# A change to a kernel

A Trainium2 kernel in raw Bass. Each change is traced through the code before it is run; then its result is given, and at the end why.

## The inputs

The reference program's inputs, by name, type and shape:

~~~text
x: float32 [8, 512, 32, 32]
L0_conv_Wq: float32 [512, 512]
L0_conv_bq: float32 [512]
L0_conv_Wk: float32 [512, 512]
L0_conv_bk: float32 [512]
L0_conv_Wv: float32 [512, 512]
L0_conv_bv: float32 [512]
L1_conv_weight: float32 [512, 512, 3, 3]
L1_conv_bias: float32 [512]
L1_conv_mask_weight: float32 [512]
L1_conv_filter: float32 [512, 1]
~~~

## The kernel

This version passes the check below. Parts that the changes do not touch are left out, as marked.

~~~python
from contextlib import ExitStack
import numpy as np
import concourse.bass as bass
from concourse import mybir
F32 = mybir.dt.float32
F16 = mybir.dt.float16
I32 = mybir.dt.int32
ALU = mybir.AluOpType
ACT = mybir.ActivationFunctionType
AX = mybir.AxisListType
P = 128
B, C, HW = 8, 512, 32
S = HW * HW
NC = C // P
HALF = 512
TOK = 128
# ... lines 17 to 20 left out
HPI = S // TOK
HPH = HALF // TOK
GRP = 16
WSCALE = 256.0
# ... lines 25 to 34 left out
PAIRS = B // 2
K8 = 2 * NC
PW = HW + 2
TJ = HW // 4
BLK = PW * (TJ + 1)
RK = 4 * BLK
NPOS = 6
U_AT = (0, 2, 3, 4, 5, 1)
VN = K8 * PW * TJ
B_Q, B_K, B_CONV, B_MASKW, B_FILT = 0, 4, 8, 12, 16
class Count:
# ... lines 46 to 52 left out
    def value(self):
        return self.n if self.i is None else self.i * self.per + self.n
# ... lines 55 to 60 left out
def ring_items(u, nxt, prev, v_units, stat):
# ... lines 62 to 67 left out
    if u in stat:
        at["d"].append(("stat", stat.index(u)))
    if prev and u == 2:
        at["d"].append(("den", 0))
    if prev == "direct":
        at["d"] = [x for x in at["d"] if x[0] != "den"]
    return at
# ... lines 75 to 99 stand in the diff
    x1 = nc.dram_tensor("x1_scratch", (B, C, S), F32, kind="Internal").ap()
    u_dram = nc.dram_tensor("u_scratch", (P, NPOS * 2, UQ * UC), F16, kind="Internal").ap()
    u_unit = u_dram.rearrange("p a (q n) -> q p a n", n=UC)
    x1_pair = x1.rearrange("(g i) (c p) s -> g c p i s", p=P, i=2)
# ... lines 104 to 107 left out
    with top:
        def sem(name):
            return top.enter_context(nc.semaphore(name))
# ... lines 111 to 113 left out
        prm = sb(top, "prm", [P, 20], F32)
# ... lines 115 to 136 left out
        s1 = {n: sem(n) for n in (
            "w_loaded0", "w_loaded1", "w_hi_done", "w_split", "x_loaded", "x_first0", "x_first1", "x_first2",
            "x_first3", "xr_loaded0", "xr_loaded1", "kb_clear", "fixed_set", "xn_ready", "xn_hi", "xn_split",
            "qk_ready", "qk_out", "qk_full", "qk_split", "qk_moved", "ring_full", "ring_free",
# ... lines 141 to 143 left out
        def statistics(dve, signal, step, cols):
            def chain(ins):
                ins.then_inc(signal, 1)
                step.n += 1
# ... lines 148 to 173 left out
        S2_MOM, S2_AGG, S2_DEV, S2_STEPS = stat_steps(K8)
        def root(signal, end, cols):
# ... lines 176 to 179 left out
            g.tensor_tensor(rs, v, fixed[:, 0, 0:cols], ALU.pow).then_inc(signal, 1)
# ... lines 181 to 185 left out
            g.tensor_tensor(t, t, fixed[:, 0, 0:cols], ALU.mult).then_inc(signal, 1)
            g.wait_ge(signal, done + 4)
            g.tensor_tensor(t, t, fixed[:, 1, 0:cols], ALU.add).then_inc(signal, 1)
# ... lines 189 to 191 left out
            g.tensor_tensor(nb, gmv[:, 0:cols, 0], rs, ALU.mult).then_inc(signal, 1)
            g.wait_ge(signal, done + 7)
            g.tensor_tensor(nb, nb, fixed[:, 2, 0:cols], ALU.mult).then_inc(signal, 1)
# ... lines 195 to 203 left out
        xn32 = sb(st1, "xn32", [P, HALF], F32)
# ... lines 205 to 209 left out
        qk32 = sb(st1, "qk32", [P, 2, HALF], F32)
        val, xr, k_a, q_a, k_b, q_b = ([] for _ in range(6))
        for half in range(2):
# ... lines 213 to 216 left out
            own = [(val, "val", [P, HPH, C], F32), (xr, "xr", [P, NC, HALF], F32)] + [
                (v, name, [P, SEG, HALF], F16) for v, name in ((k_a, "k_a"), (q_a, "q_a"), (k_b, "k_b"), (q_b, "q_b"))]
            for v, name, shape, dt in own if half == 0 else own[2:] + own[:2]:
# ... lines 220 to 231 left out
        PER_RING = HPI * (16 + 1 + 1) + 2 * HPH + 2
        def tokens(s):
            return s // HPH, slice((s % HPH) * TOK, (s % HPH + 1) * TOK)
        st1.close()
        st2 = top.enter_context(ExitStack())
        tile2 = [sb(st2, f"tile2_{n}", [P, 2, S], F32) for n in range(2)]
        r_mem = sb(st2, "r_mem", [P, K8 * RK + TJ + 1], F32)
        tab_mem = sb(st2, "tab_mem", [P, 2, K8, 4 * (TJ + 1)], F32)
# ... lines 240 to 248 left out
        m_sum = sb(st2, "m_sum", [P, 512], F32)
        m_dif = sb(st2, "m_dif", [P, 512], F32)
        y = sb(st2, "y", [P, NC, 4, 512], F32)
# ... lines 252 to 258 stand in the diff
        r_flat = r_mem[:, 0:K8 * RK].rearrange("p (q k n) -> p k q n", k=K8, q=4)
        r_row, r_left = (r_mem[:, lo:lo + K8 * RK].rearrange("p (r w) -> p r w", w=TJ + 1) for lo in (0, TJ))
        r_blk = r_mem[:, 0:K8 * RK].rearrange("p (b n) -> p b n", n=BLK)
        QR = K8 * PW
        d_of = [r_left[:, 3 * QR - 1:4 * QR - 1, 0:TJ]] + [r_row[:, q * QR:(q + 1) * QR, 0:TJ] for q in range(4)] \
            + [r_row[:, 0:QR, 1:TJ + 1]]
# ... lines 265 to 268 left out
        def v_rows(v):
            return v.rearrange("p (r w) -> p r w", w=TJ)
        s2 = {n: sem(n) for n in (
            "u_loaded0", "u_loaded1", "u_loaded2", "u_loaded3", "u_used", "tile_in0", "tile_in1", "stat2_step",
            "tile_summed", "sum2_full", "sum2_free", "pad_clear", "mask_step", "tables", "r_normed", "mask_out", "mask_used",
            "relu_done", "v_step", "v_made", "v_cast", "v_split", "conv_full", "free0", "free1", "y_step",
            "final_done", "res_in0", "res_in1", "y_stored0", "y_stored1", "tile_stored0", "tile_stored1")}
        def bank_at(pos, co):
            return bank[4 * (pos % 2) + co]
        def free_sem(pos):
            return s2[f"free{pos % 2}"]
        def freed(pair, pos, co):
# ... lines 281 to 285 left out
        def _(sp):
# ... lines 287 to 290 left out
            sp.dma_start(prm[:], chan).then_inc(s_const, 16)
# ... lines 292 to 299 left out
            def move_qk(which, t, half, first=False):
# ... lines 301 to 306 left out
                for e in range(2):
                    src = slice(e * D, (e + 1) * D)
                    for dst, p0 in hi_to:
                        sp.dma_start(dst[half][p0:p0 + D, e::2, :], qk_hi[src, which]).then_inc(s1["qk_moved"], 16)
                    dst, p0 = lo_to
                    sp.dma_start(dst[half][p0:p0 + D, e::2, :], qk_lo[src, which]).then_inc(s1["qk_moved"], 16)
# ... lines 313 to 337 left out
            def load_x(img, n):
# ... lines 339 to 341 left out
                    sp.wait_ge(s_stat, img * STAT_STEPS + NC * n)
                if n == 3:
                    sp.wait_ge(s1["xn_hi"], 8 * img + 4)
# ... lines 345 to 360 stand in the diff
                if n >= NU:
                    m = n - NU
                    if m % 3 == 2:
                        sp.wait_ge(s2["conv_full"], NC * (m // 3 + 1))
# ... lines 365 to 368 left out
            def slot(img, s, prev=True, nxt=True, more=True, ahead=True):
                t = img * 2 + s // HPH
                r = s % HPH
                unit = len(UNIT_SLOTS) * img + (UNIT_SLOTS.index(s) if s in UNIT_SLOTS else 0)
                if s - 1 in UNIT_SLOTS:
                    k = UNIT_SLOTS.index(s - 1)
# ... lines 375 to 377 left out
                if s == 3 and more and ahead:
                    load_x(img + 1, 3)
                if s == 3 and more and not ahead:
                    sp.wait_ge(s1["xn_hi"], 8 * (B - 1) + 4)
# ... lines 382 to 400 stand in the diff
                    move_qk(1, t + 1, 1 - s // HPH)
                if r == 1 and (s < HPH or more):
                    sp.wait_ge(s1["x1_stored"], 16 + 16 * t)
                    if s < HPH:
# ... lines 405 to 407 left out
                    sp.dma_start(xr[1 - s // HPH][:], src).then_inc(s1[f"xr_loaded{1 - s // HPH}"], 16)
                if prev:
                    send_sums(img * HPI + s - 1)
                if s == 0 and ahead:
# ... lines 412 to 416 left out
                if nxt:
                    send_shift(img * HPI + s + 1, (s + 1) % HPI)
# ... lines 419 to 426 stand in the diff
                        store_x1(t - 1, img - 1, 1)
                    else:
# ... lines 429 to 443 left out
            for s in range(1, HPI):
                slot(B - 2, s, ahead=False)
            slot(B - 1, 0, ahead=False)
# ... lines 447 to 454 left out
            sp.wait_ge(s1["scores_full"], 16 * B * HPI)
            sp.wait_ge(s1["x1_stored"], 16 + 16 * 2 * B)
            def load_res(pair, co):
                if pair == PAIRS - 1 and co >= 2:
                    sp.wait_ge(s2["r_normed"], K8 * pair + 2 * (co + 1))
                    sp.dma_start(tile2[co % 2][:], x1_pair[pair, co]).then_inc(s2[f"res_in{co % 2}"], 16)
                    return
                uses = 2 * pair + co // 2
                if uses > 0:
                    sp.wait_ge(s2[f"y_stored{co % 2}"], 16 * uses)
                sp.dma_start(res[co % 2][:], x1_pair[pair, co]).then_inc(s2[f"res_in{co % 2}"], 16)
            def store_out(pair, co):
                sp.wait_ge(s2["final_done"], NC * pair + co + 1)
                if pair == PAIRS - 1 and co >= 2:
                    sp.dma_start(out_pair[pair, co], tile2[co % 2][:]).then_inc(s2[f"tile_stored{co % 2}"], 16)
                else:
                    sp.dma_start(out_pair[pair, co], res[co % 2][:]).then_inc(s2[f"y_stored{co % 2}"], 16)
            for pair in range(PAIRS):
                for pos in range(NPOS):
                    for ky in range(3):
                        n = 3 * (NPOS * pair + pos) + ky + 3
                        if n < 3 * NPOS * PAIRS:
# ... lines 477 to 487 left out
                        if at == (4, 0):
                            load_res(pair, 0)
                            load_res(pair, 1)
                            if pair == PAIRS - 1:
                                load_res(pair, 2)
                                load_res(pair, 3)
                        if pair == 0 and at == (0, 0) or 0 < pair + 1 < PAIRS - 1 and at == (5, 1):
                            nxt = 1 if at == (0, 0) else pair + 2
                            load_tile(nxt, 0)
                            load_tile(nxt, 1)
                        if pair < PAIRS - 1:
                            if at in ((0, 1), (0, 2)):
                                load_tile(pair + 1, 1 + ky)
                            if at == (2, 2):
                                load_tile(pair + 1, 4)
                                load_tile(pair + 1, 5)
            for co in range(NC):
                store_out(PAIRS - 1, co)
            for b in range(2):
                sp.wait_ge(s2[f"y_stored{b}"], 16 * (2 * PAIRS - 1))
                sp.wait_ge(s2[f"tile_stored{b}"], 16)
        @block.tensor
        def _(pe):
# ... lines 511 to 522 left out
            def first_pair_stat(k):
                dst = take()
                pe.wait_ge(s2["stat2_step"], (S2_AGG, S2_DEV)[k])
# ... lines 526 to 595 left out
            def weigh(h, s, kc):
                if kc == 0:
                    pe.wait_ge(s1["pv_out"], h + 1)
                    pe.wait_ge(s1["value_out"], h + 1)
# ... lines 600 to 609 left out
            def slot(img, s, prev=True, nxt=True, more=True):
# ... lines 611 to 614 left out
                for u in range(UNITS):
# ... lines 616 to 632 left out
                    if u == 0 and nxt and r == 3:
                        pe.wait_ge(s1["qk_moved"], 192 * (t + 2))
# ... lines 635 to 659 left out
            pe.wait_ge(s1["qk_moved"], 192)
# ... lines 661 to 678 left out
            def group_sum(pair, k):
                pe.wait_ge(s2["stat2_step"], S2_STEPS * pair + (S2_AGG, S2_DEV)[k])
                pe.wait_ge(free_sem(k), freed(pair - 1, k, NC - 1))
                statistics_sum(pe, bank_at(k, NC - 1), k, K8).then_inc(s2["sum2_full"], 1)
# ... lines 683 to 692 left out
            def bank_wait(pair, pos, co):
# ... lines 694 to 700 left out
                if g == 1 and co == 0:
                    pe.wait_ge(s1["pv_out"], B * HPI + 1)
            for pair in range(PAIRS):
                for pos in range(NPOS):
                    g = NPOS * pair + pos
                    last = g == NPOS * PAIRS - 1
                    pe.wait_ge(s2["v_split"], g + 1)
                    for ky in range(3):
# ... lines 709 to 711 left out
                        for co in range(NC):
# ... lines 713 to 715 left out
                            if ky == 2:
                                mm.then_inc(s2["conv_full"], 1)
# ... lines 718 to 721 left out
                    for co in range(NC) if last else ():
# ... lines 723 to 725 left out
                        mm.then_inc(s2["conv_full"], 1)
        @block.scalar
        def _(act):
            def normed(img, half, c, first=False):
# ... lines 730 to 745 left out
            def qk_evacuate(t, which, j, first=False):
# ... lines 747 to 750 left out
                act.activation(qk32[:, j % 2], src[:], ACT.Identity, bias=prm[:, col:col + 1],
                               scale=1.0 / WSCALE).then_inc(s1["qk_full"], 1)
                if j == 0 and not first:
                    act.wait_ge(s1["qk_moved"], 192 * t)
                act.activation(qk_hi[:, which, j], src[:], ACT.Identity, bias=prm[:, col:col + 1],
                               scale=1.0 / WSCALE).then_inc(s1["qk_out"], 1)
# ... lines 757 to 763 left out
            def evacuate_pv(h):
                act.wait_ge(s1["pv_done"], 8 + 16 * (h + 1))
                act.wait_ge(s1["o_done"], h + 1)
                act.activation(pv_sb[:], pv_bank[:], ACT.Copy).then_inc(s1["pv_out"], 1)
            def unit_first(q):
                act.wait_ge(s1["u_in"], 16 * q + 16)
                act.activation(u_g[:], u_g[:], ACT.Copy, scale=WSCALE).then_inc(s1["u_act"], 1)
# ... lines 771 to 779 left out
            def unit_third(q):
                act.wait_ge(s1["u_out2"], 16 * q + 16)
                act.wait_ge(s1["u_pool"], 9 + 9 * q + 8)
# ... lines 783 to 796 stand in the diff
                if g >= NV:
                    act.wait_ge(s2["conv_full"], NC * (g - NV + 1))
                act.activation(v_ring2[g % NV][:, 0], v32[:], ACT.Copy).then_inc(s2["v_cast"], 1)
            def evacuate_first(pair, pos, co):
                g = NPOS * pair + pos
                act.wait_ge(s2["conv_full"], NC * g + co + 1)
                if pair > 0:
                    act.wait_ge(s2["final_done"], NC * (pair - 1) + co + 1)
                act.activation(y[:, co, pos], bank_at(pos, co)[:], ACT.Copy,
                               scale=(1.0 / 1024, -1.0 / 1536, 0.0, 1.0 / 6144)[pos]).then_inc(free_sem(pos), 1)
            def slot(img, s, prev=True, more=True):
                h = img * HPI + s
                t = img * 2 + s // HPH
                r = s % HPH
                for u in range(UNITS):
# ... lines 812 to 816 left out
                    if r < 2 and u % 2 and (s < HPH or more) and (prev or s):
                        qk_evacuate(t + 1, r, u // 2)
                    if s in (2, 6) and more and u % 2:
                        normed(img + 1, s // HPH, u // 2)
                    if s in UNIT_SLOTS:
                        q = len(UNIT_SLOTS) * img + UNIT_SLOTS.index(s)
# ... lines 823 to 827 left out
                            unit_third(q)
                    if not more:
                        if (s, u) == TAIL_NORM[0]:
# ... lines 831 to 844 stand in the diff
            act.sem_inc(s1["exp_done"], 4)
            act.sem_inc(s1["qk_out"], 1)
            act.sem_inc(s1["pv_out"], 1)
# ... lines 848 to 850 left out
            act.activation(w_hi[:, 1].rearrange("p c n -> p (c n)"), stage[:, 0].rearrange("p c n -> p (c n)"),
                           ACT.Copy, scale=WSCALE).then_inc(s1["w_hi_done"], 1)
            act.wait_ge(s_const, 48)
            for c in range(NC):
                normed(0, 0, c, first=True)
# ... lines 856 to 858 left out
            for c in range(NC):
                normed(0, 1, c, first=True)
# ... lines 861 to 875 left out
            for pair in range(PAIRS):
                more = pair < PAIRS - 1
                g = NPOS * pair
# ... lines 879 to 883 left out
                    evacuate_first(pair, 1, co)
                cast_v(g + 5)
# ... lines 886 to 892 stand in the diff
                if more:
                    for n in range(K8):
# ... lines 895 to 898 left out
        def _(pool):
            def add_tile(h, s, kc):
# ... lines 901 to 904 left out
                nc.gpsimd.tensor_tensor(acc, in0, prob[:, (2 * kc + 1) % 8], ALU.add).then_inc(s1["sum1"], 1)
            def divide(h):
                pool.wait_ge(s1["pv_out"], 1 + h + 1)
                pool.wait_ge(s1["recip_in"], 32 * (h + 1))
                nc.gpsimd.tensor_tensor(den_sb[:], pv_sb[:], den_sb[:], ALU.mult).then_inc(s1["o_done"], 1)
            def residual(h, s):
# ... lines 911 to 913 left out
                nc.gpsimd.tensor_tensor(xr[half][:, :, tok], xr[half][:, :, tok], o_v, ALU.add)\
                    .then_inc(s1["resid_done"], 1)
            def unit_first(q):
# ... lines 917 to 919 left out
                nc.gpsimd.tensor_tensor(u_t[:, 0], u_g[:, 0], u_g[:, 1], ALU.add).then_inc(s1["u_pool"], 1)
                pool.wait_ge(s1["u_pool"], 9 * q + 9 + 2)
                nc.gpsimd.tensor_tensor(u_t[:, 1], u_t[:, 0], u_g[:, 2], ALU.subtract).then_inc(s1["u_pool"], 1)
                nc.gpsimd.tensor_tensor(u_t[:, 0], u_t[:, 0], u_g[:, 2], ALU.add).then_inc(s1["u_pool"], 1)
            def unit_second(q):
# ... lines 925 to 927 left out
                nc.gpsimd.tensor_tensor(u_g[:, 0], u_g[:, 0], u_g[:, 1], ALU.add).then_inc(s1["u_pool"], 1)
                pool.wait_ge(s1["u_pool"], 9 * q + 9 + 6)
                nc.gpsimd.tensor_tensor(u_t[:, 1], u_g[:, 0], u_g[:, 2], ALU.subtract).then_inc(s1["u_pool"], 1)
                nc.gpsimd.tensor_tensor(u_t[:, 0], u_g[:, 0], u_g[:, 2], ALU.add).then_inc(s1["u_pool"], 1)
            def unit_third(q):
                pool.wait_ge(s1["u_act"], 6 * q + 6)
                nc.gpsimd.tensor_tensor(u_w[2][:, :, 1], u_t[:], u_w[2][:, :, 0], ALU.subtract)\
                    .then_inc(s1["u_pool"], 1)
# ... lines 936 to 949 stand in the diff
                    .then_inc(s2["mask_out"], 1)
            def slot(img, s, prev=True, more=True):
# ... lines 952 to 968 stand in the diff
                        divide(h - 1)
                    if u == 7 and prev:
                        if s % HPH == 1:
                            pool.wait_ge(s1[f"xr_loaded{s // HPH}"], 16 * (img + 1))
                        residual(h - 1, (s - 1) % HPI)
                    if s in UNIT_SLOTS:
                        q = len(UNIT_SLOTS) * img + UNIT_SLOTS.index(s)
# ... lines 976 to 978 left out
                            unit_second(q)
                        if u == 7:
# ... lines 981 to 987 stand in the diff
            pool.wait_ge(s1["fixed_set"], 3)
            for v in (k_b[0], q_b[0]):
# ... lines 990 to 1010 left out
            for pair in range(1, PAIRS):
                root(s2["stat2_step"], S2_STEPS * (pair + 1), K8)
# ... lines 1013 to 1015 left out
        def _(dve):
# ... lines 1017 to 1025 left out
            moments2, aggregate2, centre2, finish2 = statistics(dve, s2["stat2_step"], step2, K8)
            def split_norm(img, half, c, first=False):
                src = psum_acc[:, c // 2, c % 2] if first else xn32[:]
# ... lines 1029 to 1039 left out
            def add_tile(h, s, kc):
# ... lines 1041 to 1044 left out
                dve.tensor_tensor(acc, in0, prob[:, (2 * kc) % 8], ALU.add).then_inc(s1["sum0"], 1)
# ... lines 1046 to 1062 left out
            def value_item(h, half, g):
                src = item()
                dve.scalar_tensor_tensor(out=val[half][:, g], in0=src[:], scalar=1.0 / WSCALE, in1=bv_row[:],
                                         op0=ALU.mult, op1=ALU.add).then_inc(s1["value_out"], 1)
                dve.wait_ge(s1["value_out"], h + 1)
# ... lines 1068 to 1091 left out
            def chain(ins):
                ins.then_inc(s2["mask_step"], 1)
                mstep.n += 1
# ... lines 1095 to 1110 stand in the diff
                dve.sem_inc(s2["tile_summed"], 1)
                own = slice(2 * c, 2 * c + 2)
                chain(dve.tensor_tensor(raw_w, raw, cst[:, C_ROWI + 1:C_ROWI + 1 + HW].unsqueeze(1).unsqueeze(1)
                                        .broadcast_to([P, 2, 2, HW]), ALU.mult))
                chain(dve.tensor_reduce(mxy[:, 2, own], raw[:, 0], AX.X, ALU.add))
                sync()
                chain(dve.tensor_reduce(mxy[:, 0:2, own], raw_w, AX.X, ALU.add))
            def tile_sums(pair, c):
                row_sums(pair, c)
                for i in range(2):
                    column_sums(pair, c, i)
                weigh_sums(pair, c)
            def group_sum(pair, k):
                dve.wait_ge(s2["sum2_full"], 2 * (pair - 1) + k + 1)
                (centre2, finish2)[k](bank_at(k, NC - 1), s2["sum2_free"])
# ... lines 1126 to 1129 left out
            def centres(pair):
                dve.wait_ge(s2["stat2_step"], S2_STEPS * (pair + 1))
                sync()
                chain(dve.tensor_tensor(mxy[:, 0:3], mxy[:, 0:3], rstd[:].unsqueeze(1).broadcast_to([P, 3, K8]), ALU.mult))
                sync()
                for a, n in ((0, HW * (HW + 1) // 2 * HW), (1, HW * (HW + 1) // 2 * HW), (2, S)):
                    chain(dve.scalar_tensor_tensor(out=mxy[:, a], in0=nbias[:], scalar=float(n), in1=mxy[:, a],
                                                   op0=ALU.mult, op1=ALU.add))
                sync()
                chain(dve.tensor_scalar(mxy[:, 2], mxy[:, 2], 1e-9, None, ALU.max))
                sync()
                chain(dve.reciprocal(mxy[:, 3], mxy[:, 2]))
                sync()
                for a in range(2):
                    chain(dve.tensor_tensor(mxy[:, a], mxy[:, a], mxy[:, 3], ALU.mult))
                sync()
                chain(dve.tensor_scalar(mxy[:, 0:2], mxy[:, 0:2], 1.0, float(HW), ALU.max, ALU.min))
                sync()
                chain(dve.tensor_scalar(mxy[:, 0:2], mxy[:, 0:2], ROUND, ROUND, ALU.add, ALU.subtract))
                sync()
                chain(dve.tensor_scalar(mxy[:, 0:2], mxy[:, 0:2], 2.0 / (HW - 1), -1.0 - 2.0 / (HW - 1),
                                        ALU.mult, ALU.add))
                sync()
            def make_tables(pair):
                if pair == 0:
                    dve.wait_ge(s1["qk_moved"], 192 * 2 * B)
                sync()
                chain(dve.tensor_tensor(wrow, table(C_ROWP, PW), over(mxy[:, 0], PW), ALU.subtract))
                chain(dve.tensor_tensor(wcol, table(C_COLP, 4 * (TJ + 1)), over(mxy[:, 1], 4 * (TJ + 1)),
                                        ALU.subtract))
                sync()
                for w in (wrow, wcol):
                    chain(dve.scalar_tensor_tensor(out=w, in0=w, scalar=-1.0, in1=w,
                                                   op0=ALU.mult, op1=ALU.max))
                sync()
                for w, n in ((wrow, PW), (wcol, 4 * (TJ + 1))):
                    w4 = w.rearrange("p (c i) w -> p c i w", i=2)
                    chain(dve.tensor_tensor(w4, w4, mwf[:].unsqueeze(2).unsqueeze(3).broadcast_to([P, NC, 2, n]),
                                            ALU.mult))
                sync()
                chain(dve.tensor_scalar(wrow, wrow, -1.0, 1.0, ALU.mult, ALU.add))
                sync()
                dve.sem_inc(s2["tables"], 1)
# ... lines 1173 to 1179 stand in the diff
                ins.then_inc(s2["v_step"], 1)
                vstep.n += 1
            def blend(out, a, f, b):
                return dve.scalar_tensor_tensor(out=v_rows(out), in0=a, scalar=f, in1=b, op0=ALU.mult, op1=ALU.add)
            def make_v(pair, pos):
                g = NPOS * pair + pos
# ... lines 1186 to 1205 left out
                elif pos in (1, 2):
                    ins = dve.tensor_tensor(v32[:], t_a[:], t_b[:], (ALU.add, ALU.subtract)[pos - 1])
# ... lines 1208 to 1210 left out
            def split_v(pair, pos):
                g = NPOS * pair + pos
                v = v_ring2[g % NV]
                dve.wait_ge(s2["v_cast"], g + 1)
                dve.wait_ge(s2["v_made"], g + 1)
                dve.tensor_tensor(v[:, 1], v32[:], v[:, 0], ALU.subtract).then_inc(s2["v_split"], 1)
            def y_chain(ins):
                ins.then_inc(s2["y_step"], 1)
                ystep.n += 1
            def y_sync():
                dve.wait_ge(s2["y_step"], ystep.n)
            def add_m(out, m, f, other):
                return dve.scalar_tensor_tensor(out=out, in0=m, scalar=f, in1=other, op0=ALU.mult, op1=ALU.add)
            def evacuate(pair, pos, co):
                dve.wait_ge(s2["conv_full"], NC * (NPOS * pair + pos) + co + 1)
                m = bank_at(pos, co)[:]
                y0, y1, y2, y3 = (y[:, co, k] for k in range(4))
                if pos == 2:
                    dve.wait_ge(free_sem(1), freed(pair, 1, co))
                    y_chain(add_m(y2, m, -1.0 / 1536, y1))
                    add_m(y1, m, 1.0 / 1536, y1).then_inc(free_sem(2), 1)
                    dve.wait_ge(free_sem(0), freed(pair, 0, co))
                    y_sync()
                    y_chain(dve.tensor_tensor(y0, y0, y2, ALU.add))
                elif pos == 4:
                    dve.wait_ge(free_sem(3), freed(pair, 3, co))
                    y_sync()
                    y_chain(add_m(m_sum[:], m, 1.0 / 6144, y3))
                    step_sum = ystep.n
                    add_m(m_dif[:], m, -1.0 / 6144, y3).then_inc(free_sem(4), 1)
                    dve.wait_ge(s2["y_step"], step_sum)
                    dve.wait_ge(free_sem(2), freed(pair, 2, co))
                    y_chain(dve.tensor_tensor(y0, y0, m_sum[:], ALU.add))
                    y_chain(add_m(y2, m_sum[:], 4.0, y2))
                    dve.wait_ge(free_sem(4), freed(pair, 4, co))
                    y_chain(add_m(y3, m_dif[:], 8.0, y1))
                    y_chain(add_m(y1, m_dif[:], 2.0, y1))
# ... lines 1248 to 1256 stand in the diff
                                         scalar=prm[:, B_CONV + co:B_CONV + co + 1], in1=v,
                                         op0=ALU.add, op1=ALU.add).then_inc(s2["final_done"], 1)
            def slot(img, s, prev=True, nxt=True, more=True, ahead=True):
                h = img * HPI + s
                t = img * 2 + s // HPH
                r = s % HPH
                proj = r < 3 and (s < HPH or more)
                for u in range(UNITS):
# ... lines 1265 to 1268 left out
                    for place in "abcd":
                        if place == "c":
                            if s in (2, 6) and more and u in (2, 4, 6):
                                split_norm(img + 1, s // HPH, u // 2 - 1)
                            if s in (3, 7) and more and u == 0:
                                split_norm(img + 1, s // HPH, 3)
# ... lines 1275 to 1280 left out
                        if place == "d" and u in (1, 2) and (s == 0 and ahead or s == 1 and more):
# ... lines 1282 to 1285 left out
                        for kind, a in items[place]:
                            if kind == "max":
                                max_item(h + 1, a)
                            elif kind == "value":
                                value_item(4 * (t + 1) + a, 1 - s // HPH, a)
# ... lines 1291 to 1299 left out
                    if s < HPH or more:
# ... lines 1301 to 1307 left out
                        if r == 2 and u == 0:
                            split_qk(t + 1, 1, 3)
                    if u == 4 and prev:
# ... lines 1311 to 1351 stand in the diff
            for v in (k_b[1], q_b[1]):
                dve.memset(words(v)[D:P], 0.0).then_inc(s1["kb_clear"], 1)
            for c in range(NC):
# ... lines 1355 to 1361 left out
            for n, k in enumerate((1, 0, 2)):
# ... lines 1363 to 1366 left out
                if n:
                    dve.tensor_scalar(hi, src, WSCALE, None, ALU.mult).then_inc(s1["w_hi_done"], 1)
                dve.wait_ge(s1["w_hi_done"], n + 1)
                dve.scalar_tensor_tensor(out=lo, in0=src, scalar=WSCALE, in1=hi,
# ... lines 1371 to 1378 left out
            for g in range(HPH):
# ... lines 1380 to 1403 left out
            for pair in range(PAIRS):
# ... lines 1405 to 1412 left out
                if more:
                    for i in range(2):
                        tile_moments(pair + 1, 0, i)
                split_v(pair, 3)
                if more:
                    tile_sums(pair + 1, 0)
                    for i in range(2):
                        tile_moments(pair + 1, 1, i)
                    tile_sums(pair + 1, 1)
                if pair > 0:
                    final(pair - 1, 2)
                    final(pair - 1, 3)
                make_v(pair, 4)
                if more:
                    for c in (2, 3):
                        for i in range(2):
                            tile_moments(pair + 1, c, i)
                    aggregate2()
                split_v(pair, 4)
# ... lines 1432 to 1435 left out
                split_v(pair, 5)
# ... lines 1437 to 1439 left out
                for co in range(NC):
                    evacuate(pair, 2, co)
# ... lines 1442 to 1447 left out
                for co in range(NC):
                    evacuate(pair, 4, co)
                    if co == 0 and more:
                        split_v(pair + 1, 0)
                        make_v(pair + 1, 1)
                if more:
# ... lines 1454 to 1461 stand in the diff
    c[:, C_ID:C_ID + P] = np.eye(P)
    c[:, C_GRP:C_GRP + P] = np.kron(np.eye(P // GRP), np.full((GRP, GRP), 1.0 / GRP))
    c[:, C_ONE:C_ONE + D] = 1.0
    lin = np.linspace(-1.0, 1.0, HW)
    c[:, C_ROWI + 1:C_ROWI + 1 + HW] = np.arange(1, HW + 1)
    c[:, C_ROWP + 1:C_ROWP + 1 + HW] = lin
    for q in range(4):
        lo = q * (TJ + 1)
        c[:, C_COLI + lo:C_COLI + lo + TJ] = np.arange(1, HW + 1)[q::4]
        c[:, C_COLP + lo:C_COLP + lo + TJ] = lin[q::4]
    return c
def kernel(**inputs):
# ... lines 1474 to 1497 left out
    return r.results[0]["out"].reshape(B, C, HW, HW)
~~~

## The check

Each version is built for the chip and then run in the instruction-level simulator with its race detector on. The run must end, and the outputs must be finite and agree with the reference within bounds. A version can fail by a data race, a semaphore race, a deadlock, NaN or inf, wrong values, a read of memory that it has not written, or a refusal by the build. The simulator fills memory that was never written with NaN and refuses most reads of bytes that still belong to an earlier tile.

## Change 1, to the kernel above

~~~diff
--- before.py
+++ after.py
@@ -75,25 +75,28 @@
 def stat_units(s, more):
     if more:
         return (4, 6) if s == 1 else ()
-    return (2, 4) if s == 3 else ()
+    return (4, 6) if s == 2 else ()
 DIRECT = HPH + 1
 def den_direct(s, more):
     return not more and s >= HPI - DIRECT
-NORM_ORDER = (4, 5, 6, 7, 0, 1, 2, 3)
-TAIL_TILE = {(-4, 1): (0, "mean 0"), (-4, 3): (0, "mean 1"), (-4, 5): (0, "rows"), (-4, 6): (0, "cols 0"), (-4, 7): (0, "cols 1"),
-             (0, 1): (1, "mean 0"), (0, 3): (1, "mean 1"), (0, 5): (1, "rows"), (0, 6): (1, "cols 0"), (0, 7): (1, "cols 1"),
-             (1, 3): (2, "mean 0"), (1, 5): (2, "mean 1"), (1, 6): (2, "rows"), (1, 7): (2, "cols 0"), (2, 3): (2, "cols 1"),
-             (2, 5): (3, "mean 0"), (2, 7): (3, "mean 1"), (3, 2): (3, "rows"), (3, 4): (3, "cols 0"), (3, 6): (3, "cols 1")}
-TAIL_NORM = ((3, 6), (4, 0), (4, 2), (4, 4), (4, 6), (5, 0), (5, 2), (5, 4))
-TAIL_MASK_OUT = ((4, 3), (4, 4), (4, 6), (5, 0), (5, 1), (5, 2), (5, 4), (5, 6))
-TAIL_MASK = ((4, 4), (4, 6), (4, 7), (5, 0), (5, 2), (5, 4), (5, 6), (5, 7))
-TAIL_RELU = ((5, 0), (5, 2), (5, 4), (5, 6), (5, 6), (6, 0), (6, 0), (6, 2))
-def tile_home(pair, c):
-    return int(c == 3) if pair == 0 else c % 2
+def norm_order(pair):
+    return (4, 5, 6, 7, 0, 1, 2, 3) if pair else (6, 7, 4, 5, 2, 3, 0, 1)
+TAIL_TILE = {(-4, 1): (0, "mean 0"), (-4, 3): (0, "mean 1"), (-4, 5): (0, "rows"), (-4, 6): (0, "cols 0"), (-4, 7): (0, "cols 1, last"),
+             (-3, 2): (1, "mean 0"), (-3, 3): (1, "mean 1"), (-3, 5): (1, "rows"), (-3, 6): (1, "cols 0"), (-3, 7): (1, "cols 1, last"),
+             (0, 0): (2, "mean 0"), (0, 1): (2, "mean 1"), (0, 3): (2, "cols 0"), (0, 5): (2, "cols 1"), (0, 6): (2, "rows, last"),
+             (1, 1): (3, "mean 0"), (1, 3): (3, "mean 1"), (1, 5): (3, "cols 0"), (1, 6): (3, "rows"), (2, 6): (3, "cols 1, last")}
+TAIL_NORM = ((3, 2), (3, 4), (3, 6), (4, 0), (4, 2), (4, 4), (4, 6), (5, 0))
+TAIL_MASK_OUT = ((3, 5), (3, 6), (4, 0), (4, 2), (4, 4), (4, 6), (5, 0), (5, 2))
+TAIL_MASK = ((3, 6), (3, 7), (4, 2), (4, 4), (4, 6), (4, 7), (5, 2), (5, 4))
+TAIL_RELU = ((4, 0), (4, 0), (4, 4), (4, 6), (5, 0), (5, 0), (5, 4), (5, 6))
+def tile_home(pair, c, again):
+    if pair == 0:
+        return 1 - c % 2 if again else 0
+    return c % 2
 def tile_loads(pair, c, again):
     if pair == 0:
-        return ((4, 2, 3, 1) if again else (1, 2, 3, 1))[c]
-    return (3 * pair + 1, 3 * pair - 1)[c % 2] + (3 if again and c < 2 else c // 2 + 1)
+        return ((2, 5, 1, 4) if again else (1, 2, 3, 4))[c]
+    return (3 * pair + 2, 3 * pair - 1)[c % 2] + (3 if again and c < 2 else c // 2 + 1)
 def build(nc, x, wqT, wkT, wvT, chan, bv, wcu, const, out):
     x_img = x.rearrange("b (c p) s -> b p c s", p=P)
     out_img = out.rearrange("b (c p) s -> b p c s", p=P)
@@ -252,7 +255,7 @@
         res = [sb(st2, f"res{n}", [P, 2, S], F32) for n in range(2)]
         raw2 = sb(st2, "raw2", [P, 512], F32)
         def raw_sums(pair, c):
-            own = raw2[:] if pair else qk32[:, 0] if c == 3 else xn32[:]
+            own = raw2[:] if pair else xn32[:]
             return (own[:, k * 4 * HW:(k + 1) * 4 * HW].rearrange("p (a i n) -> p a i n", a=2, i=2) for k in range(2))
         NV, NU = len(v_ring2), len(u_slab)
         r_k = r_mem[:, 0:K8 * RK].rearrange("p (q k h w) -> p k q h w", k=K8, q=4, h=PW)
@@ -345,16 +348,18 @@
                 half = n % 2
                 sp.dma_start(xs[:], x_img[img][:, :, half * HALF:(half + 1) * HALF]).then_inc(s1["x_loaded"], 16)
             def load_tile(pair, n):
-                c, again = n % NC, n >= NC
+                again = n >= NC
+                c = (n % NC) if pair or not again else (2, 1, 0)[n - NC]
                 if n < 2 and pair > 0:
                     sp.wait_ge(s2["r_normed"], K8 * (pair - 1) + 2 * (n + 3))
-                before = (None, 0, 1, None, 2, 3)[n] if pair == 0 else n - 2
-                if before is not None and before >= 0:
-                    sp.wait_ge(s2["stat2_step"], S2_STEPS * pair + 4 * (before + 1))
-                    sp.wait_ge(s2["tile_summed"], NC * pair + before + 1)
-                if again:
-                    sp.wait_ge(s2["r_normed"], K8 * pair + 2 * (n - 3))
-                home = c % 2 if again else tile_home(pair, c)
+                summed = (0, 1, 2, 3, 0, 4, 0)[n] if pair == 0 else n - 1
+                if summed > 0:
+                    sp.wait_ge(s2["stat2_step"], S2_STEPS * pair + 4 * summed)
+                    sp.wait_ge(s2["tile_summed"], NC * pair + summed)
+                normed = 2 * (n - NC + (pair > 0))
+                if again and normed > 0:
+                    sp.wait_ge(s2["r_normed"], K8 * pair + normed)
+                home = tile_home(pair, c, again)
                 sp.dma_start(tile2[home][:], x1_pair[pair, c]).then_inc(s2[f"tile_in{home}"], 16)
             def load_slab(n):
                 at, ky = U_AT[n // 3 % NPOS], n % 3
@@ -382,19 +387,21 @@
                     sp.wait_ge(s1["x1_stored"], 16 + 16 * 4)
                     load_tile(0, 0)
                 if s == 5 and more and not ahead:
-                    sp.wait_ge(s2["stat2_step"], 4)
-                    sp.wait_ge(s2["tile_summed"], 1)
+                    load_tile(0, 1)
+                if s == 6 and more and not ahead:
+                    sp.wait_ge(s2["stat2_step"], 8)
+                    sp.wait_ge(s2["tile_summed"], 2)
                     load_x(img + 1, 3)
                 if s == 7 and more and ahead:
                     load_x(img + 2, 0)
                 if s == 7 and more and not ahead:
                     sp.wait_ge(s1["xn_hi"], 8 * B)
-                    load_tile(0, 1)
+                    load_tile(0, 2)
                 if s == 2 and not more:
                     sp.wait_ge(s1["qk_out"], 1 + 16 * B)
-                    load_tile(0, 3)
+                    load_tile(0, 4)
                 if s == 4 and not more:
-                    load_tile(0, 4)
+                    load_tile(0, 6)
                 if r == 1 and (s < HPH or more):
                     move_qk(0, t + 1, 1 - s // HPH)
                 if r == 2 and (s < HPH or more):
@@ -419,8 +426,8 @@
                 if s in UNIT_SLOTS:
                     store_unit(unit, 1)
                 if s == 0 and not ahead:
-                    load_tile(0, 2)
-                if s == 4 and not more:
+                    load_tile(0, 3)
+                if s == 3 and not more:
                     load_tile(0, 5)
                 if r == 0 and prev:
                     if s == 0:
@@ -783,14 +790,15 @@
                 act.activation(u_w[2][:, :, 0], u_t[:], ACT.Copy).then_inc(s1["u_act"], 1)
             def norm_tile(pair, n):
                 c, i = n // 2, n % 2
-                act.wait_ge(s2[f"tile_in{c % 2}"], 16 * tile_loads(pair, c, True))
+                home = tile_home(pair, c, True)
+                act.wait_ge(s2[f"tile_in{home}"], 16 * tile_loads(pair, c, True))
                 act.activation(r_k[:, n, :, 1:HW + 1, 0:TJ].rearrange("p q h w -> p h w q"),
-                               tile2[c % 2][:, i].rearrange("p (h w q) -> p h w q", h=HW, q=4),
+                               tile2[home][:, i].rearrange("p (h w q) -> p h w q", h=HW, q=4),
                                ACT.Identity, bias=nbias[:, n:n + 1], scale=rstd[:, n:n + 1])\
                     .then_inc(s2["r_normed"], 1)
             def relu(pair, n):
                 act.wait_ge(s2["mask_used"], K8 * pair + n + 1)
-                v = r_flat[:, NORM_ORDER[n]]
+                v = r_flat[:, norm_order(pair)[n]]
                 act.activation(v, v, ACT.Relu).then_inc(s2["relu_done"], 1)
             def cast_v(g):
                 act.wait_ge(s2["v_made"], g + 1)
@@ -831,14 +839,14 @@
                             act.wait_ge(s2["stat2_step"], S2_STEPS)
                             act.wait_ge(s2["pad_clear"], 3)
                         if (s, u) in TAIL_NORM:
-                            norm_tile(0, NORM_ORDER[TAIL_NORM.index((s, u))])
+                            norm_tile(0, norm_order(0)[TAIL_NORM.index((s, u))])
                         for n in range(K8):
                             if TAIL_RELU[n] == (s, u):
                                 relu(0, n)
-                        if s == 6 and u == 6:
+                        if s == 6 and u == 0:
                             act.wait_ge(s1["x1_stored"], 16 + 16 * (2 * B - 1))
                             cast_v(0)
-                        if s == 7 and u == 3:
+                        if s == 7 and u == 1:
                             for n in range(3):
                                 act.wait_ge(s1[f"u_out{n}"], 16 + 16 * UQ)
                             cast_v(1)
@@ -886,7 +894,7 @@
                 if more:
                     act.wait_ge(s2["stat2_step"], S2_STEPS * (pair + 2))
                     act.wait_ge(s2["v_made"], g + 6)
-                    for n in NORM_ORDER:
+                    for n in norm_order(pair + 1):
                         norm_tile(pair + 1, n)
                 for co in range(NC):
                     evacuate_first(pair, 3, co)
@@ -936,14 +944,13 @@
             def mask_tile(pair, n):
                 if n == 0:
                     pool.wait_ge(s2["tables"], pair + 1)
-                    if pair == 0:
-                        pool.wait_ge(s1["pv_out"], 1 + B * HPI - HPH)
-                    else:
+                    if pair > 0:
                         pool.wait_ge(s2["v_made"], NPOS * pair)
-                if n >= 2:
-                    pool.wait_ge(s2["mask_used"], K8 * pair + n - 1)
+                free = n if pair == 0 else n - 1
+                if free >= 1:
+                    pool.wait_ge(s2["mask_used"], K8 * pair + free)
                 wide = [P, 4, PW, TJ + 1]
-                k = NORM_ORDER[n]
+                k = norm_order(pair)[n]
                 nc.gpsimd.tensor_tensor(
                     mask_v[n % 2].rearrange("p q (h w) -> p q h w", h=PW), wrow[:, k].unsqueeze(1).unsqueeze(3).broadcast_to(wide),
                     wcol[:, k].rearrange("p (q w) -> p q w", q=4).unsqueeze(2).broadcast_to(wide), ALU.subtract)\
@@ -952,17 +959,18 @@
                 h = img * HPI + s
                 for u in range(UNITS):
                     if not more:
-                        if s == 3 and u == 3:
-                            pool.wait_ge(s1["qk_moved"], 192 * 2 * B)
-                            pool.wait_ge(s1["value_out"], B * HPI)
-                            pool.wait_ge(s2["mask_step"], 6 * (NC - 1))
-                            nc.gpsimd.memset(r_row[:, :, TJ:TJ + 1], 0.0).then_inc(s2["pad_clear"], 1)
-                            nc.gpsimd.memset(r_blk[:, :, 0:TJ], 0.0).then_inc(s2["pad_clear"], 1)
-                            nc.gpsimd.memset(r_blk[:, :, BLK - TJ - 1:BLK - 1], 0.0).then_inc(s2["pad_clear"], 1)
                         if (s, u) in TAIL_MASK_OUT:
                             mask_tile(0, TAIL_MASK_OUT.index((s, u)))
                     if u == 0 and prev and not den_direct(s - 1, more):
                         add_tile(h - 1, (s - 1) % HPI, SEG - 1)
+                    if not more:
+                        if s == 3 and u == 0:
+                            pool.wait_ge(s1["qk_moved"], 192 * 2 * B)
+                            pool.wait_ge(s1["value_out"], B * HPI)
+                            pool.wait_ge(s2["mask_step"], 6 * NC)
+                            nc.gpsimd.memset(r_row[:, :, TJ:TJ + 1], 0.0).then_inc(s2["pad_clear"], 1)
+                            nc.gpsimd.memset(r_blk[:, :, 0:TJ], 0.0).then_inc(s2["pad_clear"], 1)
+                            nc.gpsimd.memset(r_blk[:, :, BLK - TJ - 1:BLK - 1], 0.0).then_inc(s2["pad_clear"], 1)
                     if u >= 2 and not den_direct(s, more):
                         add_tile(h, s, u - 1)
                     if u == 6 and prev:
@@ -981,7 +989,7 @@
                             unit_third(q)
                     if s == 1 and u == 6 and more:
                         root(s_stat, (img + 2) * STAT_STEPS, NC)
-                    if s == 3 and u == 4 and not more:
+                    if s == 2 and u == 7 and not more:
                         root(s2["stat2_step"], S2_STEPS, K8)
             for k, value in enumerate((-0.5, 1.5, -1.0)):
                 nc.gpsimd.memset(fixed[:, k], value).then_inc(s1["fixed_set"], 1)
@@ -1095,16 +1103,16 @@
             def sync():
                 dve.wait_ge(s2["mask_step"], mstep.n)
             def tile_moments(pair, c, i):
-                home = tile_home(pair, c)
+                home = tile_home(pair, c, False)
                 dve.wait_ge(s2[f"tile_in{home}"], 16 * tile_loads(pair, c, False))
                 for half in range(2):
                     moments2(2 * c + i, half, tile2[home][:, i, half * HALF:(half + 1) * HALF])
             def row_sums(pair, c):
                 raw, _ = raw_sums(pair, c)
-                chain(dve.tensor_reduce(raw[:, 0], tile2[tile_home(pair, c)][:].rearrange("p i (h w) -> p i h w", w=HW), AX.X, ALU.add))
+                chain(dve.tensor_reduce(raw[:, 0], tile2[tile_home(pair, c, False)][:].rearrange("p i (h w) -> p i h w", w=HW), AX.X, ALU.add))
             def column_sums(pair, c, i):
                 raw, _ = raw_sums(pair, c)
-                chain(dve.tensor_reduce(raw[:, 1, i], tile2[tile_home(pair, c)][:, i].rearrange("p (h w) -> p w h", w=HW), AX.X, ALU.add))
+                chain(dve.tensor_reduce(raw[:, 1, i], tile2[tile_home(pair, c, False)][:, i].rearrange("p (h w) -> p w h", w=HW), AX.X, ALU.add))
             def weigh_sums(pair, c):
                 raw, raw_w = raw_sums(pair, c)
                 sync()
@@ -1173,7 +1181,7 @@
             def mask_tile(pair, n):
                 dve.wait_ge(s2["mask_out"], K8 * pair + n + 1)
                 dve.wait_ge(s2["r_normed"], K8 * pair + n + 1)
-                v = r_flat[:, NORM_ORDER[n]]
+                v = r_flat[:, norm_order(pair)[n]]
                 dve.scalar_tensor_tensor(out=v, in0=mask_v[n % 2], scalar=-1.0, in1=v,
                                          op0=ALU.max, op1=ALU.mult).then_inc(s2["mask_used"], 1)
             def v_chain(ins):
@@ -1248,9 +1256,22 @@
                 else:
                     dve.wait_ge(s2["y_step"], ystep.n)
                     add_m(y3, m, 1.0 / WSCALE, y3).then_inc(free_sem(5), 1)
+            def prepare_last(co):
+                own = (res, tile2)[co // 2][co % 2]
+                v = own[:].rearrange("p i (n k) -> p (i n) k", k=4)
+                dve.wait_ge(s2[f"res_in{co % 2}"], 16 * (2 * (PAIRS - 1) + co // 2 + 1))
+                y_sync()
+                y_chain(dve.scalar_tensor_tensor(out=v, in0=y[:, co].rearrange("p k n -> p n k"),
+                                                 scalar=prm[:, B_CONV + co:B_CONV + co + 1], in1=v,
+                                                 op0=ALU.add, op1=ALU.add))
+            def finish_last(co):
+                own = (res, tile2)[co // 2][co % 2]
+                v = own[:].rearrange("p i (n k) -> p (i n) k", k=4)[:, :, 3]
+                dve.wait_ge(s2["conv_full"], NC * (NPOS * PAIRS - 1) + co + 1)
+                y_sync()
+                add_m(v, bank_at(NPOS - 1, co)[:], 1.0 / WSCALE, v).then_inc(s2["final_done"], 1)
             def final(pair, co):
-                own = tile2[co % 2] if pair == PAIRS - 1 and co >= 2 else res[co % 2]
-                v = own[:].rearrange("p i (n k) -> p (i n) k", k=4)
+                v = res[co % 2][:].rearrange("p i (n k) -> p (i n) k", k=4)
                 dve.wait_ge(free_sem(5), freed(pair, 5, co))
                 dve.wait_ge(s2[f"res_in{co % 2}"], 16 * (2 * pair + co // 2 + 1))
                 dve.scalar_tensor_tensor(out=v, in0=y[:, co].rearrange("p k n -> p n k"),
@@ -1311,41 +1332,41 @@
                         invert_sums(h - 1)
                     if not more or s == 0 and not ahead:
                         tail(s, u)
-                    if s == 4 and more and not ahead:
-                        tail(-4, u)
+                    if s in (4, 5) and more and not ahead:
+                        tail(s - HPI, u)
             def tail(s, u):
                 if (s, u) in TAIL_TILE:
                     c, part = TAIL_TILE[s, u]
-                    if part == "rows":
+                    if part.startswith("rows"):
                         row_sums(0, c)
                     elif part.startswith("cols"):
-                        column_sums(0, c, int(part[-1]))
-                        if part == "cols 1":
-                            weigh_sums(0, c)
+                        column_sums(0, c, int(part[5]))
                     else:
-                        tile_moments(0, c, int(part[-1]))
-                if (s, u) == (3, 0):
+                        tile_moments(0, c, int(part[5]))
+                    if part.endswith("last"):
+                        weigh_sums(0, c)
+                if (s, u) == (2, 3):
                     aggregate2()
-                if (s, u) == (3, 7):
+                if (s, u) == (3, 1):
                     chain(dve.tensor_scalar(mwf[:], prm[:, B_FILT:B_FILT + NC], 1.0, None, ALU.is_equal))
                     sync()
                     chain(dve.tensor_tensor(mwf[:], mwf[:], prm[:, B_MASKW:B_MASKW + NC], ALU.mult))
-                if (s, u) == (4, 0):
+                if (s, u) == (3, 2):
                     centres(0)
-                if (s, u) == (4, 2):
+                if (s, u) == (3, 4):
                     make_tables(0)
                 if (s, u) in TAIL_MASK:
                     mask_tile(0, TAIL_MASK.index((s, u)))
-                if (s, u) == (6, 4):
+                if (s, u) == (5, 6):
                     dve.wait_ge(s1["x1_stored"], 16 + 16 * (2 * B - 1))
                     make_v(0, 0)
-                if (s, u) == (7, 0):
+                if (s, u) == (6, 2):
                     split_v(0, 0)
-                if (s, u) == (7, 1):
+                if (s, u) == (6, 6):
                     make_v(0, 1)
+                if (s, u) == (7, 2):
+                    split_v(0, 1)
                 if (s, u) == (7, 4):
-                    split_v(0, 1)
-                if (s, u) == (7, 5):
                     make_v(0, 2)
             for name, credit in (("ring_free", 2), ("sum0", 7), ("o_done", 1), ("qk_split", 2), ("xn_split", 2)):
                 dve.sem_inc(s1[name], credit)
@@ -1454,8 +1475,9 @@
                     split_v(pair + 1, 1)
                     make_v(pair + 1, 2)
             for co in range(NC):
-                evacuate(PAIRS - 1, 5, co)
-                final(PAIRS - 1, co)
+                prepare_last(co)
+            for co in range(NC):
+                finish_last(co)
 _INS = ["x", "wqT", "wkT", "wvT", "chan", "bv", "wcu", "const"]
 def constants(np):
     c = np.zeros((P, C_END), np.float32)
~~~

### Trace

1. The hunks in order.
- Helpers: `stat_units` moves to s=2 units 4 and 6. `norm_order(0)` becomes (6,7,4,5,2,3,0,1). The TAIL tables move earlier. `tile_home` and `tile_loads` are recounted.
- `raw_sums`: tile 3 leaves `qk32[:, 0]` for `xn32`.
- `load_tile`: new waits, plus n=6.
- SP slots: n=1 at s=5, `load_x` at s=6, n=2 at s=7, n=3 at s=0, n=4 at s=2, n=5 late in s=3, n=6 at s=4.
- ACT: `norm_tile` and `relu` follow the new home and order; the casts come earlier.
- Pool `mask_tile`: the `pv_out` wait goes and the `mask_used` wait tightens for pair 0. The pad memsets move to (3,0), with `mask_step` 6*NC. `root` moves to (2,7).
- DVE: homes and tail times change; `prepare_last`/`finish_last` replace the last `evacuate`/`final`.

2. Load counts, pair 0. n=0..3 put c=0,1,2,3 in `tile2[0]`. n=4 puts c=2 in `tile2[1]`, n=5 puts c=1 in `tile2[0]`, n=6 puts c=0 in `tile2[1]`. Counts on `tile_in0`: 1,2,3,4, then 5. On `tile_in1`: 1, then 2. `((2, 5, 1, 4) if again else (1, 2, 3, 4))[c]` agrees for c=0 (2), c=1 (5), c=2 (1), c=3 (4).

3. Overwrites, pair 0. `summed` is (0,1,2,3,0,4,0). n=1 waits `stat2_step` 4 and `tile_summed` 1, and n=3 waits 12 and 3. n=5 replaces c=3, which norm indices 0 and 1 read; it waits summed 4 and `r_normed` 2*(5-4)=2. n=6 replaces c=2 and waits `r_normed` 4. These hold.

4. Pairs 1 to 3. Pair 1, home 0: the first load is number 6, and 3*1+2+1=6. Home 1: number 3, and 3-1+1=3. Three loads per home per pair keep the step. `r_normed` 6 for n=0 covers pair 0's indices 4 and 5 (c=1 in `tile2[0]`), and 8 for n=1 covers c=0 in `tile2[1]`. For pair>0, `summed = n - 1` and 2*(n-3) equal the old values.

5. Does `load_x` at s=6 hang? It waits `stat2_step` 8, made by DVE at (-3,3), and `tile_summed` 2, made at (-3,7), the last unit of slot 5. ACT first needs that x in slot 6 at u=1. Tile 1 is issued by SP in slot 5 after `tile_summed` 1 from slot 4. No printed line makes DVE slot 5 wait for SP slot 6, so no cycle appears.

6. Is `xn32` still in use when `normed` rewrites it in slot 6? `dve.sem_inc(s2["tile_summed"], 1)` stands before the three weighing instructions, which read `raw` and `raw_w` in `xn32`. The load released by it therefore does not by itself order `normed`'s write after those reads. Formerly a whole slot lay between; now none does. The start of `normed` (730 to 745) and ACT's unit waits (812 to 816) are left out, so this remains a possible race and is not settled.

7. Statistics. `aggregate2` is at (2,3), after tile 3's "mean 1" at (1,3). The ring items are at u=4 and 6 of s=2, appended at place "d", and u=2 keeps "den". There are still two stat items, so PER_RING holds. `root` at (2,7) follows the item of (2,6), and `centres(0)` at (3,2) follows `root`.

8. Pad memsets at (3,0). `mask_step` 24 is four tiles of six steps, complete after (2,6). That matches tile 3 now using `xn32`, which was formerly exempt through 6*(NC-1). The `qk_moved` and `value_out` waits are kept, and the last `add_tile` of slot 2 comes first in program order. ACT's norm at (3,2) waits `pad_clear` 3.

9. The mask chain. Pool n=0 at (3,5) waits `tables` from DVE (3,4). DVE uses it at (3,6). Pool n=1 at (3,6) waits `mask_used` 1; DVE uses n=1 at (3,7). Pool n=2 at (4,0) waits 2, and n=7 at (5,2) waits 7; DVE mask 6 is at (5,2) and mask 7 at (5,4). ReLU 0 and 1 at (4,0) need `mask_used` 2, and ReLU 7 at (5,6) needs 8. Counts close without a cycle.

10. What did the removed wait protect? The old line was `pool.wait_ge(s1["pv_out"], 1 + B * HPI - HPH)`, which is 61. One is the initial credit, so 60 evacuations, h=0 to 59, slot 3 of the last image included. That is the moment the half-0 attention buffers stop being read by PE. The `mask_used` waits already guarded reuse of `mask_v`, and `tables` guarded its inputs; the only thing left for a `pv_out` wait is the stage-1 memory under the freshly opened `mask_v`. `st1.close()` precedes the `st2` allocations, so they may share addresses. The allocation of `mask_v` is left out, but no diff line moves it.

11. Following that to slot 3. Pool writes `mask_v[0]` at (3,5) and `mask_v[1]` at (3,6). PE in slot 3 of the last image still has scores and `weigh` steps of half 0 for u=6 and 7, and h=59 is evacuated only after `pv_done` 8+16*60. The remaining waits before the mask write are `tables`, which rests on `qk_moved` 192*2*B, and, from n=1, `mask_used`. Those come from loading the next half and from DVE and ACT work. None says PE has finished half 0. Requiring n instead of n-1 serialises masks against masks only.

12. Could another line order it? `make_tables` waits `qk_moved` and DVE's own `mask_step`; `r_normed` rests on `tile_in`, `stat2_step` and `pad_clear`. The x1_stored wait for half 0 stands only before `make_v(0, 0)` and `cast_v(0)`. Engines run independently and meet only through semaphores, as the Trainium skill's architecture page states. If `mask_v` lies over half-0 memory, the write and PE's reads are unordered.

13. The end of the kernel. `prepare_last` adds y, bias and residual after `y_sync`; `res_in` is 7 and 8. `finish_last` waits `conv_full` 92+co+1 and `y_sync`, then adds bank/256 to k=3 of v, 512 elements at step 4. That is one PSUM tensor input, which is legal on VectorE. The sums equal the old ones, and `final_done` still rises four times.

14. Early `make_v(0, 0)` at (5,6) keeps its x1_stored wait. Its cast at (6,0), split at (6,2) and next make at (6,6) stay in order, and cast 1 at (7,1) keeps the `u_out` waits.

15. Weighing. Counts, homes and the tail algebra are consistent, so wrong values and a hang look unlikely. The strongest fault is the dropped `pv_out` guard, with mask writes moved into the slot it excluded. The `xn32` weighing against `normed` is second. Both depend partly on layout or waits not printed, so a pass stays possible. The forecast is a data race, first on `mask_v` at (3,5).

Verdict before the run: it fails with a data race (chance of passing: 46 in 100).

### Result

The version failed with a semaphore race.

~~~text
SemaphoreRace: DVE (I-17906) waits for semaphore $178 res_in0 >= 112, which can be met by SP (I-1121) (incremented it to 112) and also by SP (I-1125) (incremented it to 128): on hardware the wait may pass after either.
~~~

## Trying a fix

The message names DVE's wait for `res_in0` >= 112 and two SP increments, to 112 and to 128. With `PAIRS` 4, 112 is 16 * 7, so the wait is `prepare_last(0)`. Pairs 0 to 2 make six loads; `load_res(3, 0)` is the seventh and `load_res(3, 2)` the eighth. The eighth waits only `r_normed` 30 and is issued alongside the seventh, so its increment is ordered neither after the wait nor after the seventh's. The change moved the wait ahead of the last position's `conv_full` wait, which `evacuate(PAIRS - 1, 5, co)` used to make first; likely that supplied the order. `res_in1` has the same slip with co 1 and 3. A repair must give the late `tile2` loads another count. `tile_in0` and `tile_in1` end at 14 and 11 loads, and `r_normed` 30 and 32 follow their last waits.

~~~diff
--- before.py
+++ after.py
@@ -465,5 +465,5 @@
                 if pair == PAIRS - 1 and co >= 2:
                     sp.wait_ge(s2["r_normed"], K8 * pair + 2 * (co + 1))
-                    sp.dma_start(tile2[co % 2][:], x1_pair[pair, co]).then_inc(s2[f"res_in{co % 2}"], 16)
+                    sp.dma_start(tile2[co % 2][:], x1_pair[pair, co]).then_inc(s2[f"tile_in{co % 2}"], 16)
                     return
                 uses = 2 * pair + co // 2
@@ -1260,5 +1260,8 @@
                 own = (res, tile2)[co // 2][co % 2]
                 v = own[:].rearrange("p i (n k) -> p (i n) k", k=4)
-                dve.wait_ge(s2[f"res_in{co % 2}"], 16 * (2 * (PAIRS - 1) + co // 2 + 1))
+                if co < 2:
+                    dve.wait_ge(s2[f"res_in{co}"], 16 * (2 * (PAIRS - 1) + 1))
+                else:
+                    dve.wait_ge(s2[f"tile_in{co % 2}"], 16 * (tile_loads(PAIRS - 1, co % 2, True) + 1))
                 y_sync()
                 y_chain(dve.scalar_tensor_tensor(out=v, in0=y[:, co].rearrange("p k n -> p n k"),
~~~

`res_in0` and `res_in1` now end at 112, so the reported wait has one way to pass. The late loads raise `tile_in0` to 240 and `tile_in1` to 192, after ACT's waits for 224 and 176, and `prepare_last` waits for exactly those values. No semaphore or space is added. The main risk is a data race the first message hid, on `mask_v` without its `pv_out` wait or on `xn32`; both rest partly on left-out lines. Chance of passing: 77 in 100.

The patched version passed the check.

The run confirms that the late `tile2` loads no longer disturb DVE's wait for the residual, and it reported no further race; the patched version was not run on a chip. The patch cures the fault: each threshold now stands for one known set of loads. It adds no wait on SP and gives up no overlap. Fresh semaphores for these two loads, raised in `load_res`, would serve as well. The try's "likely that supplied the order" is a guess about left-out lines. Its "must" is too strong: another count is one repair, and a wait on SP for the seventh load, `res_in` >= 112, before the eighth is issued would also order the two increments.

## Why change 1 failed

The rule that decides the case: on a DMA semaphore, an increment that need not have landed by a wait for at least a count, and that the wait did not count, is safe only when it is ordered after the wait, or after the increments that the wait counted. The Trainium skill's DMA page gives the reason: the engines of a DMA finish independently, so two DMAs in flight on one semaphore can fill each other's count.

The shared semaphore also stands in the passing kernel, where `final` followed the last `evacuate`. Likely both loads had landed by then, but no printed line orders them. A chip could be harmed: DVE could add into `res[0]` before its data has landed.

The trace in hindsight. Step 13 went wrong. It wrote "`res_in` is 7 and 8" and treated the counts as proof, assuming that a reached threshold shows which load is done. It never visited `load_res`, where `if pair == PAIRS - 1 and co >= 2:` sends a second load to the same semaphore without waiting for the first. Nor did it ask what was lost when the wait moved ahead of the last `conv_full` wait. Those printed lines and the DMA page's advice of one semaphore per in-flight slot would have shown the race.

Steps 10 to 12 built the forecast on the removed `pv_out` wait and a conditional overlap of `mask_v`. The patched version changes neither that nor the `xn32` order of step 6, and its check reported no race there; that says nothing about a chip. Step 15 called the counts consistent and ranked a conditional overlap first, though printed lines could show that the `res_in0` count was unsafe.

To carry over. When a change moves a wait on a DMA semaphore earlier, list every DMA that can be in flight on that semaphore at that point. A threshold below the total of their increments does not show which transfer has landed, unless each increment that it leaves out is ordered after the wait or after the increments that the wait counts.
